# A change to a kernel

A Trainium2 kernel in raw Bass. Each change is traced through the code before it is run; then its result is given, and at the end why.

## The inputs

From the reference program:

~~~python
kernel_name = 'mk_conv_preact_d1_conv_nchw128_fff1d3'
_drawn_inputs = setup_inputs
def setup_inputs(seed: int = 0):
    np.random.seed(seed)
    _w = jnp.asarray
    def _rec_inputs():
        import jax
        import jax.numpy as jnp
        _gk = jax.random.key(seed)
        x = -0.0003972 + 0.9999 * jax.random.normal(jax.random.fold_in(_gk, 1), (64, 128, 64, 25), jnp.float32)
        return x
    x = _rec_inputs()
    def _L0_conv_setup():
        import jax, jax.numpy as jnp
        import numpy as np
        N_HEAD = 8
        key = jax.random.key(seed)
        ks = jax.random.split(key, 5)
        N, C, T, V = (64, 128, 64, 25)
        x = jax.random.normal(ks[0], (N, C, T, V), dtype=jnp.float32)
        Wa = jax.random.normal(ks[1], (C, C), dtype=jnp.float32) * (1.0 / np.sqrt(C))
        ba = jax.random.normal(ks[2], (C,), dtype=jnp.float32) * 0.01
        Wp = jax.random.normal(ks[3], (C, C), dtype=jnp.float32) * (1.0 / np.sqrt(C))
        bp = jax.random.normal(ks[4], (C,), dtype=jnp.float32) * 0.01
        temp = jnp.ones((N_HEAD, 1), dtype=jnp.float32)
        denom_bias = jnp.zeros((N_HEAD, 1, 1), dtype=jnp.float32)
        return {'x': x, 'Wa': Wa, 'ba': ba, 'Wp': Wp, 'bp': bp, 'temp': temp, 'denom_bias': denom_bias}
    _L0_conv_all = _L0_conv_setup()
    _L0_conv_in = {k: v for k, v in _L0_conv_all.items() if k in ('Wa', 'ba', 'Wp', 'bp', 'temp', 'denom_bias', )}
    del _L0_conv_all
    return {
        "x": x,
        "L0_conv_Wa": _L0_conv_in["Wa"],
        "L0_conv_ba": _L0_conv_in["ba"],
        "L0_conv_Wp": _L0_conv_in["Wp"],
        "L0_conv_bp": _L0_conv_in["bp"],
        "L0_conv_temp": _L0_conv_in["temp"],
        "L0_conv_denom_bias": _L0_conv_in["denom_bias"],
    }
def setup_inputs(seed=0):
    import zlib
    import numpy as np
    out = dict(_drawn_inputs(seed))
    spreads = {'L0_conv_temp': (1.0, 0.6), 'L0_conv_denom_bias': (0.0, 2.0)}
    factors = {'L0_conv_Wa': 25.622, 'L0_conv_ba': 200.0, 'L0_conv_Wp': 25.876, 'L0_conv_bp': 8.0}
    for name, (base, spread) in spreads.items():
        noise = np.random.default_rng([zlib.crc32(name.encode()), seed]).standard_normal(out[name].shape)
        drawn = base * np.exp(spread * noise) if base else spread * noise
        out[name] = jnp.asarray(drawn.astype(out[name].dtype))
    for name, factor in factors.items():
        out[name] = (out[name] * factor).astype(out[name].dtype)
    return out
~~~

## The kernel

This version passes the check below.

~~~python
import concourse.bass as bass
from concourse import mybir
from contextlib import ExitStack
N, C, T, V = 64, 128, 64, 25
TV = T * V
HEADS, GROUPS = 8, 32
HD = C // HEADS
BATCH, QUARTERS, EIGHTHS, PARTS = 2, 4, 8, 3
Q, EI = TV // QUARTERS, TV // EIGHTHS
HALF = TV // 2
RING = 8
STAT, WIDE, HEAD, SOFT, SCAN, PROJ, STORE = 0, 1, 2, 4, 5, 6, 7
SLOTS = N + STORE
GN_EPS, CUM_EPS, DENOM_MIN = 1e-5, 1e-8, 1e-12
FLOOR = 2.0 ** -64
LN_SCALE = 2.0 ** -32
MATRICES = ["ident", "group4", "mean_spread", "before", "same", "same_eps", "first_eps", "shift"]
BANK = 512
def pieces(lo, hi):
    out = []
    while lo < hi:
        end = min(hi, (lo // BANK + 1) * BANK)
        out.append((lo, end))
        lo = end
    return out
def conv_preact(nc, x, wa_t, wp_t, chan, rows, mats, sel, pick, group32, out):
    f32, bf16 = mybir.dt.float32, mybir.dt.bfloat16
    ALU, ACT, AX = mybir.AluOpType, mybir.ActivationFunctionType, mybir.AxisListType
    x_v = x.rearrange("n c t v -> n c (t v)")
    out_v = out.rearrange("n c t v -> n c (t v)")
    with ExitStack() as ctx:
        def sb(name, shape, dtype=f32):
            return ctx.enter_context(nc.sbuf_tensor(name, shape, dtype))
        def sem(name):
            return ctx.enter_context(nc.semaphore(name))
        xt = [sb(f"x{i}", [C, TV]) for i in range(RING)]
        wt = [sb(f"w{i}", [C, TV]) for i in range(RING)]
        wsq1 = [sb(f"wsq1_{i}", [C, TV]) for i in range(RING)]
        wsq = [sb(f"wsq{i}", [C, TV]) for i in range(2)]
        cum = [sb(f"cum{i}", [C, TV]) for i in range(2)]
        wa_sb, wp_sb = sb("wa", [C, C]), sb("wp", [C, C])
        wa_scaled = [sb(f"wa_scaled{i}", [C, C]) for i in range(2)]
        residual = [sb(f"residual{i}", [C, C]) for i in range(RING)]
        m_sb = sb("mats", [C, len(MATRICES), C])
        mat = {name: m_sb[:, i, :] for i, name in enumerate(MATRICES)}
        sel_f = sb("sel_f", [PARTS * 32, 2 * BATCH, C])
        sel_sb = sb("sel", [PARTS * 32, 2 * BATCH, C], bf16)
        pick_sb = sb("pick", [C, 2 * BATCH, 32])
        headw = sb("headw", [C, 2 * BATCH, 32])
        group_sb = sb("group32", [C, GROUPS])
        chan_sb = sb("chan", [C, 3])
        rows_sb = sb("rows", [C, 2 + EIGHTHS])
        c_row = sb("c_row", [C, 1])
        eps_gn = sb("eps_gn", [C, 1])
        gsum = sb("gsum", [C, RING])
        negm = sb("negm", [C, RING])
        ssq = sb("ssq", [C, RING])
        lvar = sb("lvar", [C, RING])
        rstd = sb("rstd", [C, RING])
        rstd1 = sb("rstd1", [C, RING])
        nmr = sb("nmr", [C, RING])
        bias_w = sb("bias_w", [C, RING])
        bias_o = sb("bias_o", [C, RING])
        E = sb("E", [C, EI])
        Ef = sb("Ef", [C, EI + 1])
        D = sb("D", [C, EI])
        spread_f = sb("spread_f", [C, 2, EI])
        rest = sb("rest", [C, 2, EI])
        parts = sb("parts", [C, PARTS, 2 * EI], bf16)
        stack = [sb(f"stack{i}", [PARTS * 32, QUARTERS, 2 * EI], bf16) for i in range(2)]
        rho, Nr = spread_f[:, 0, :], spread_f[:, 1, :]
        qmax, qmax8, rmax, ebias, esum = (sb("qmax", [C, 1]), sb("qmax8", [C, EIGHTHS]), sb("rmax", [C, 1]),
                                          sb("ebias", [C, 1]), sb("esum", [C, 1]))
        sums = sb("sums", [C, 2])
        nrs = sb("nrs", [C, 1])
        units = [ctx.enter_context(nc.psum_tensor(f"unit{i}", [C, 2 * BANK], f32)) for i in range(3)]
        head_ps = ctx.enter_context(nc.psum_tensor("head_ps", [C, BANK], f32))
        stat_ps = ctx.enter_context(nc.psum_tensor("stat_ps", [C, BANK], f32))
        W_UNITS, O_UNIT, R_UNITS, N_UNITS = (0, 1), 2, (0, 1), (0, 1)
        consts_loaded, setup_dve = sem("consts_loaded"), sem("setup_dve")
        x_loaded = [sem(f"x_loaded{i}") for i in range(RING)]
        stored = [sem(f"stored{i}") for i in range(RING)]
        gsum_ps, gsum_done, mean_ps, negm_done = sem("gsum_ps"), sem("gsum_done"), sem("mean_ps"), sem("negm_done")
        ssq_done, var_ps, lvar_done, rstd_done = sem("ssq_done"), sem("var_ps"), sem("lvar_done"), sem("rstd_done")
        nmr_done, bias_o_done, bias_ps, bias_w_done = (sem("nmr_done"), sem("bias_o_done"), sem("bias_ps"),
                                                       sem("bias_w_done"))
        wa_scaled_done, rstd1_done, residual_done = sem("wa_scaled_done"), sem("rstd1_done"), sem("residual_done")
        w_ps, wsq_done, w_done = sem("w_ps"), sem("wsq_done"), sem("w_done")
        cum_done, clamp_done, lncum_done, rcum_done = (sem("cum_done"), sem("clamp_done"), sem("lncum_done"),
                                                       sem("rcum_done"))
        wsq1_done, ratio_done, head_done = sem("wsq1_done"), sem("ratio_done"), sem("head_done")
        qmax_done, qmax8_done, qmax_ps, rmax_done, ebias_done = (sem("qmax_done"), sem("qmax8_done"), sem("qmax_ps"),
                                                                 sem("rmax_done"), sem("ebias_done"))
        e_done, floor_done, sums_ps, sums_done, d_done = (sem("e_done"), sem("floor_done"), sem("sums_ps"),
                                                          sem("sums_done"), sem("d_done"))
        prev_done, nrs_done, neg_done, re_done, rho_done, q_done, n_done = (sem("prev_done"), sem("nrs_done"), sem("neg_done"), sem("re_done"),
                                                                  sem("rho_done"), sem("q_done"), sem("n_done"))
        hi_done, rest_done, mid_done, lo_done = sem("hi_done"), sem("rest_done"), sem("mid_done"), sem("lo_done")
        stacked = [sem("stacked0"), sem("stacked1")]
        pool_passed, sp_passed = sem("pool_passed"), sem("sp_passed")
        rho_ps, g_done, lng_done, rg_done = sem("rho_ps"), sem("g_done"), sem("lng_done"), sem("rg_done")
        n_ps, wn_done, y_done, o_ps, o_done = sem("n_ps"), sem("wn_done"), sem("y_done"), sem("o_ps"), sem("o_done")
        loads = [(wa_sb, wa_t), (wp_sb, wp_t), (m_sb, mats), (sel_f, sel), (pick_sb, pick), (group_sb, group32),
                 (chan_sb, chan), (rows_sb, rows)]
        SETUP = 16 * len(loads)
        def halves(h):
            return slice(h * HALF, (h + 1) * HALF)
        def run_slots(eng, slot, last_turn=N // RING):
            for k in range(RING):
                slot(k, 0, k, lambda lag, k=k: k - lag >= 0)
            with eng.Fori(1, last_turn) as turn:
                for u in range(RING):
                    slot(turn * RING + u, turn, u, lambda lag: True)
            for k in range(last_turn * RING, SLOTS):
                slot(k, k // RING, k % RING, lambda lag, k=k: k - lag < N)
        def batches(turn, u):
            return turn * (RING // BATCH) + ((u - SOFT) // BATCH + 1)
        def softmax_slot(u, there):
            return u % BATCH == 0 and there(SOFT)
        block = ctx.enter_context(nc.Block())
        @block.sync
        def _(sp):
            for t, src in loads:
                sp.dma_start(t[:], src).then_inc(consts_loaded, 16)
            for n in range(RING):
                sp.dma_start(xt[n][:, :], x_v[n, :, :]).then_inc(x_loaded[n], 16)
            def slot(k, turn, u, there):
                if there(STORE):
                    up = (u - STORE) % RING
                    sp.wait_ge(o_done, 2 * (k - STORE) + 2)
                    if not isinstance(k, int) or k + 1 < N:
                        sp.dma_start(xt[up][:, :], x_v[k + 1, :, :]).then_inc(x_loaded[up], 16)
                    sp.dma_start(out_v[k - STORE, :, :], wt[up][:, :]).then_inc(stored[up], 16)
                if softmax_slot(u, there):
                    b1 = batches(turn, u)
                    at = (u // BATCH) % 2
                    if there(STORE):
                        sp.wait_ge(n_ps, 2 * (k - STORE) + 2)
                        sp.sem_inc(sp_passed, 1)
                    for p, done in enumerate((hi_done, mid_done, lo_done)):
                        sp.wait_ge(done, b1)
                        sp.sem_inc(sp_passed, 1)
                        for j in range(QUARTERS):
                            sp.dma_start(stack[at][32 * p:32 * p + 32, j, :],
                                         parts[32 * j:32 * j + 32, p, :]).then_inc(stacked[at], 16)
            run_slots(sp, slot, N // RING - 1)
            for u in range(RING):
                sp.wait_ge(stored[u], 16 * (N // RING))
        @block.tensor
        def _(pe):
            pe.wait_ge(consts_loaded, SETUP)
            pe.wait_ge(setup_dve, 4)
            def slot(k, turn, u, there):
                softmax = softmax_slot(u, there)
                b1 = batches(turn, u)
                def spread(lag, which, done_sem, unit_of, free):
                    s, at = (u - lag) % BATCH, ((u - lag + SOFT) // BATCH) % 2
                    rows_done = QUARTERS * PARTS * 16
                    pe.wait_ge(stacked[at], rows_done * (turn * (RING // BATCH // 2) + ((u - lag) // BATCH // 2 + 1)))
                    for h in range(2):
                        free(h)
                        for odd in range(2):
                            for j in (2 * h, 2 * h + 1):
                                start = (2 * (j % 2) + odd) * EI
                                for lo, hi in pieces(start, start + EI):
                                    src = which * EI + lo - start
                                    last = nc.tensor.matmul(units[unit_of[h]][:, lo:hi],
                                                            sel_sb[:, odd * BATCH + s, :],
                                                            stack[at][:, j, src:src + hi - lo], start=True,
                                                            stop=True, skip_group_check=True)
                        last.then_inc(done_sem, 1)
                def spread_n():
                    def free(h):
                        pe.wait_ge(g_done, 2 * (k - SCAN) + h + 1)
                    spread(SCAN, 1, n_ps, N_UNITS, free)
                def spread_rho():
                    def free(h):
                        if there(WIDE):
                            pe.wait_ge(w_done, 2 * (k - WIDE) + h + 1)
                        else:
                            pe.wait_ge(wn_done, 2 * (k - SCAN - 1) + h + 1)
                    spread(SCAN, 0, rho_ps, R_UNITS, free)
                def wide(h):
                    if h == 0:
                        pe.wait_ge(wa_scaled_done, k - WIDE + 1)
                    if True:
                        if there(SCAN + 1):
                            pe.wait_ge(wn_done, 2 * (k - SCAN - 1) + h + 1)
                        elif there(HEAD):
                            pe.wait_ge(w_done, 2 * (k - HEAD) + h + 1)
                        for lo, hi in pieces(0, HALF):
                            last = nc.tensor.matmul(units[W_UNITS[h]][:, lo:hi], wa_scaled[(u - WIDE) % 2][:, :],
                                                    xt[(u - WIDE) % RING][:, h * HALF + lo:h * HALF + hi],
                                                    start=True, stop=True)
                        last.then_inc(w_ps, 1)
                def project(h):
                    up = (u - PROJ) % RING
                    if h == 0:
                        pe.wait_ge(residual_done, k - PROJ + 1)
                    if h == 1 or there(PROJ + 1):
                        pe.wait_ge(o_done, 2 * (k - PROJ) + h)
                    cuts = pieces(0, HALF)
                    for lo, hi in cuts:
                        nc.tensor.matmul(units[O_UNIT][:, lo:hi], residual[up][:, :],
                                         xt[up][:, h * HALF + lo:h * HALF + hi], start=True, stop=False)
                    if h == 0:
                        pe.wait_ge(y_done, k - PROJ + 1)
                    for lo, hi in cuts:
                        last = nc.tensor.matmul(units[O_UNIT][:, lo:hi], wp_sb[:, :],
                                                wt[up][:, h * HALF + lo:h * HALF + hi], start=False, stop=True)
                    last.then_inc(o_ps, 1)
                def heads():
                    s = (u - HEAD) % BATCH
                    pe.wait_ge(ratio_done, k - HEAD + 1)
                    if s == 0 and there(SOFT):
                        pe.wait_ge(sums_done, b1)
                        pe.wait_ge(prev_done, b1)
                    for odd in range(2):
                        for j in range(QUARTERS):
                            at = (2 * j + odd) * EI
                            last = nc.tensor.matmul(head_ps[32 * j:32 * j + 32, 0:EI],
                                                    headw[:, odd * BATCH + s, :],
                                                    cum[(u - HEAD) % 2][:, at:at + EI],
                                                    start=(s == 0 and odd == 0), stop=(s == BATCH - 1 and odd == 1),
                                                    skip_group_check=True)
                    last.then_inc(head_done, 1)
                def row_max():
                    pe.wait_ge(qmax8_done, b1)
                    nc.tensor.matmul(head_ps[:, EI:EI + EIGHTHS], mat["same"], qmax8[:, :], start=True, stop=True,
                                     skip_group_check=True).then_inc(qmax_ps, 1)
                def row_sums():
                    pe.wait_ge(floor_done, b1)
                    col = head_ps[:, Q:Q + 1]
                    nc.tensor.matmul(col, mat["before"], esum[:, :], start=True, stop=False, skip_group_check=True)
                    nc.tensor.matmul(col, mat["same_eps"], esum[:, :], start=False, stop=True, skip_group_check=True)
                    nc.tensor.matmul(head_ps[:, Q + 1:Q + 2], mat["same"], esum[:, :], start=True, stop=True,
                                     skip_group_check=True)
                    col = head_ps[:, Q + 2:Q + 3]
                    nc.tensor.matmul(col, mat["shift"], Ef[:, EI:EI + 1], start=True, stop=False,
                                     skip_group_check=True)
                    nc.tensor.matmul(col, mat["first_eps"], esum[:, :], start=False, stop=True,
                                     skip_group_check=True).then_inc(sums_ps, 1)
                def group_sums():
                    pe.wait_ge(x_loaded[u], (turn + 1) * 16)
                    if there(STAT + 1):
                        pe.wait_ge(bias_w_done, k)
                    for j in range(QUARTERS):
                        last = nc.tensor.matmul(stat_ps[32 * j:32 * j + 32, 0:Q], group_sb[:, :],
                                                xt[u][:, j * Q:(j + 1) * Q], start=True, stop=True,
                                                skip_group_check=True)
                    last.then_inc(gsum_ps, 1)
                def group_mean():
                    pe.wait_ge(gsum_done, k + 1)
                    nc.tensor.matmul(stat_ps[:, Q:Q + 1], mat["mean_spread"], gsum[:, u:u + 1], start=True,
                                     stop=True, skip_group_check=True).then_inc(mean_ps, 1)
                def group_var():
                    pe.wait_ge(ssq_done, k + 1)
                    nc.tensor.matmul(stat_ps[:, Q + 1:Q + 2], mat["group4"], ssq[:, u:u + 1], start=True,
                                     stop=True, skip_group_check=True).then_inc(var_ps, 1)
                def bias():
                    pe.wait_ge(nmr_done, k + 1)
                    nc.tensor.matmul(stat_ps[:, Q + 2:Q + 3], wa_sb[:, :], nmr[:, u:u + 1], start=True, stop=True,
                                     skip_group_check=True).then_inc(bias_ps, 1)
                if there(STAT):
                    group_sums()
                if there(WIDE):
                    wide(0)
                if there(STAT):
                    group_mean()
                if there(WIDE):
                    wide(1)
                if softmax:
                    row_max()
                if there(PROJ):
                    project(0)
                if there(SCAN):
                    spread_rho()
                if there(STAT):
                    group_var()
                if there(PROJ):
                    project(1)
                if softmax:
                    row_sums()
                if there(STAT):
                    bias()
                if there(HEAD):
                    heads()
                if there(SCAN):
                    spread_n()
            run_slots(pe, slot)
        @block.scalar
        def _(act):
            act.preload_act_table_set("natural_log_exp_and_others")
            act.wait_ge(setup_dve, 4)
            def slot(k, turn, u, there):
                b1 = batches(turn, u)
                m, um = k - WIDE, (u - WIDE) % RING
                c = cum[(u - WIDE) % 2]
                g = wsq1[(u - SCAN) % RING]
                if there(WIDE):
                    act.wait_ge(bias_w_done, m + 1)
                    if there(WIDE + 2):
                        act.wait_ge(ratio_done, m - 1)
                    if there(WIDE + RING):
                        act.wait_ge(stored[um], 16 * (turn + (u - WIDE) // RING))
                    for h in range(2):
                        act.wait_ge(w_ps, 2 * m + h + 1)
                        ps = units[W_UNITS[h]][:, 0:HALF]
                        act.activation(wsq[um % 2][:, halves(h)], ps, ACT.Square,
                                       bias=bias_w[:, um:um + 1]).then_inc(wsq_done, 1)
                        act.activation(wt[um][:, halves(h)], ps, ACT.Identity,
                                       bias=bias_w[:, um:um + 1]).then_inc(w_done, 1)
                if softmax_slot(u, there):
                    act.wait_ge(ebias_done, b1)
                    act.activation(E[:, :], head_ps[:, 0:EI], ACT.Exp, bias=ebias[:, :],
                                   accum_out=esum[:, :]).then_inc(e_done, 1)
                if there(STAT):
                    act.wait_ge(negm_done, k + 1)
                    act.activation(wsq1[u][:, :], xt[u][:, :], ACT.Square, bias=negm[:, u:u + 1],
                                   accum_out=ssq[:, u:u + 1]).then_inc(ssq_done, 1)
                if there(WIDE):
                    act.wait_ge(clamp_done, m + 1)
                    act.activation(c[:, :], c[:, :], ACT.Ln).then_inc(lncum_done, 1)
                if there(STAT):
                    act.wait_ge(var_ps, k + 1)
                    act.activation(lvar[:, u:u + 1], stat_ps[:, Q + 1:Q + 2], ACT.Ln, bias=eps_gn[:, :],
                                   scale=1.0 / (C // GROUPS * TV)).then_inc(lvar_done, 1)
                    act.wait_ge(lvar_done, k + 1)
                    act.activation(rstd[:, u:u + 1], lvar[:, u:u + 1], ACT.Exp, scale=-0.5).then_inc(rstd_done, 1)
                if there(WIDE):
                    act.wait_ge(lncum_done, m + 1)
                    act.activation(c[:, :], c[:, :], ACT.Exp, scale=-1.0).then_inc(rcum_done, 1)
                if there(SCAN):
                    act.wait_ge(g_done, 2 * (k - SCAN) + 2)
                    act.activation(g[:, :], g[:, :], ACT.Ln, scale=LN_SCALE).then_inc(lng_done, 1)
                    act.wait_ge(lng_done, k - SCAN + 1)
                    act.activation(g[:, :], g[:, :], ACT.Exp, scale=-1.0).then_inc(rg_done, 1)
            run_slots(act, slot)
        @block.gpsimd
        def _(pool):
            pool.wait_ge(consts_loaded, SETUP)
            def slot(k, turn, u, there):
                b1 = batches(turn, u)
                if there(PROJ):
                    um = (u - PROJ) % RING
                    pool.wait_ge(rg_done, k - PROJ + 1)
                    pool.wait_ge(wn_done, 2 * (k - PROJ) + 2)
                    pool.tensor_tensor(wt[um][:, :], wt[um][:, :], wsq1[um][:, :], ALU.mult).then_inc(y_done, 1)
                if there(HEAD):
                    c, q = cum[(u - HEAD) % 2], wsq[(u - HEAD) % 2]
                    pool.wait_ge(rcum_done, k - HEAD + 1)
                    pool.tensor_tensor(c[:, :], c[:, :], q[:, :], ALU.mult).then_inc(ratio_done, 1)
                if there(WIDE):
                    um = (u - WIDE) % RING
                    pool.wait_ge(wsq_done, 2 * (k - WIDE) + 2)
                    pool.sem_inc(pool_passed, 1)
                    pool.tensor_scalar(wsq1[um][:, :], wsq[um % 2][:, :], 1.0, 1.0, ALU.add,
                                       ALU.mult).then_inc(wsq1_done, 1)
                if there(STAT):
                    pool.wait_ge(rstd_done, k + 1)
                    pool.sem_inc(pool_passed, 1)
                    pool.tensor_scalar(wa_scaled[u % 2][:, :], wa_sb[:, :], rstd[:, u:u + 1], 1.0, ALU.mult,
                                       ALU.mult).then_inc(wa_scaled_done, 1)
                    pool.tensor_scalar(rstd1[:, u:u + 1], rstd[:, u:u + 1], 1.0, 1.0, ALU.add,
                                       ALU.mult).then_inc(rstd1_done, 1)
                    pool.wait_ge(rstd1_done, k + 1)
                    pool.sem_inc(pool_passed, 1)
                    pool.tensor_scalar(residual[u][:, :], mat["ident"], rstd1[:, u:u + 1], 1.0, ALU.mult,
                                       ALU.mult).then_inc(residual_done, 1)
                if softmax_slot(u, there):
                    both = spread_f[:, :, :].rearrange("p a b -> p (a b)")
                    left = rest[:, :, :].rearrange("p a b -> p (a b)")
                    pool.wait_ge(hi_done, b1)
                    pool.tensor_tensor(left, both, parts[:, 0, :], ALU.subtract).then_inc(rest_done, 1)
                    pool.wait_ge(mid_done, b1)
                    pool.tensor_tensor(parts[:, 2, :], left, parts[:, 1, :], ALU.subtract).then_inc(lo_done, 1)
            run_slots(pool, slot)
        @block.vector
        def _(dve):
            dve.wait_ge(consts_loaded, SETUP)
            dve.memset(eps_gn[:, :], GN_EPS).then_inc(setup_dve, 1)
            dve.tensor_copy(sel_sb[:, :, :], sel_f[:, :, :]).then_inc(setup_dve, 1)
            dve.tensor_scalar(headw[:, :, :], pick_sb[:, :, :], chan_sb[:, 2:3], None, ALU.mult).then_inc(setup_dve, 1)
            dve.tensor_scalar(c_row[:, :], rows_sb[:, 1:2], float(HD), rows_sb[:, 0:1], ALU.mult,
                              ALU.mult).then_inc(setup_dve, 1)
            dve.wait_ge(setup_dve, 4)
            def slot(k, turn, u, there):
                softmax = softmax_slot(u, there)
                b1 = batches(turn, u)
                both = spread_f[:, :, :].rearrange("p a b -> p (a b)")
                left = rest[:, :, :].rearrange("p a b -> p (a b)")
                c = cum[(u - WIDE) % 2]
                def project(h, lag):
                    up = (u - lag) % RING
                    dve.wait_ge(o_ps, 2 * (k - lag) + h + 1)
                    dve.scalar_tensor_tensor(out=wt[up][:, halves(h)], in0=units[O_UNIT][:, 0:HALF],
                                             scalar=bias_o[:, up:up + 1], in1=xt[up][:, halves(h)], op0=ALU.add,
                                             op1=ALU.max).then_inc(o_done, 1)
                def times_n(h):
                    um = (u - SCAN) % RING
                    dve.wait_ge(n_ps, 2 * (k - SCAN) + h + 1)
                    dve.tensor_tensor(wt[um][:, halves(h)], units[N_UNITS[h]][:, 0:HALF], wt[um][:, halves(h)],
                                      ALU.mult).then_inc(wn_done, 1)
                def running_sum(h):
                    q = wsq[(u - WIDE) % 2]
                    dve.wait_ge(wsq_done, 2 * (k - WIDE) + h + 1)
                    if h:
                        dve.wait_ge(cum_done, 2 * (k - WIDE) + 1)
                    elif there(WIDE + 2):
                        dve.wait_ge(head_done, k - WIDE - 1)
                    dve.tensor_tensor_scan(c[:, halves(h)], q[:, halves(h)], q[:, halves(h)],
                                           c[:, HALF - 1:HALF] if h else 0.0, ALU.add,
                                           ALU.bypass).then_inc(cum_done, 1)
                def clamp():
                    dve.wait_ge(cum_done, 2 * (k - WIDE) + 2)
                    dve.tensor_scalar(c[:, :], c[:, :], DENOM_MIN, None, ALU.max).then_inc(clamp_done, 1)
                def scan(h):
                    m, g = k - SCAN, wsq1[(u - SCAN) % RING]
                    if h == 0:
                        dve.wait_ge(wsq1_done, m + 1)
                    dve.wait_ge(rho_ps, 2 * m + h + 1)
                    if h:
                        dve.wait_ge(g_done, 2 * m + 1)
                    dve.tensor_tensor_scan(g[:, halves(h)], units[R_UNITS[h]][:, 0:HALF], g[:, halves(h)],
                                           g[:, HALF - 1:HALF] if h else 1.0, ALU.mult, ALU.add).then_inc(g_done, 1)
                def group_sum():
                    dve.wait_ge(gsum_ps, k + 1)
                    dve.reduce_sum(gsum[:, u:u + 1], stat_ps[:, 0:Q], axis=AX.X).then_inc(gsum_done, 1)
                def group_mean():
                    dve.wait_ge(mean_ps, k + 1)
                    dve.tensor_scalar(negm[:, u:u + 1], stat_ps[:, Q:Q + 1], -1.0 / (C // GROUPS * TV), None,
                                      ALU.mult).then_inc(negm_done, 1)
                def shifts():
                    dve.wait_ge(rstd_done, k + 1)
                    dve.tensor_tensor(nmr[:, u:u + 1], negm[:, u:u + 1], rstd[:, u:u + 1], ALU.mult).then_inc(nmr_done, 1)
                    dve.wait_ge(nmr_done, k + 1)
                    dve.tensor_tensor(bias_o[:, u:u + 1], nmr[:, u:u + 1], chan_sb[:, 1:2],
                                      ALU.add).then_inc(bias_o_done, 1)
                def bias_of_w():
                    dve.wait_ge(bias_ps, k + 1)
                    dve.tensor_tensor(bias_w[:, u:u + 1], stat_ps[:, Q + 2:Q + 3], chan_sb[:, 0:1],
                                      ALU.add).then_inc(bias_w_done, 1)
                def soft_max():
                    dve.wait_ge(head_done, b1 * BATCH)
                    dve.reduce_max(qmax[:, :], head_ps[:, 0:EI], axis=AX.X).then_inc(qmax_done, 1)
                    dve.wait_ge(qmax_done, b1)
                    dve.tensor_scalar(qmax8[:, :], rows_sb[:, 2:2 + EIGHTHS], qmax[:, :], None,
                                      ALU.mult).then_inc(qmax8_done, 1)
                def soft_bias():
                    dve.wait_ge(qmax_ps, b1)
                    dve.reduce_max(rmax[:, :], head_ps[:, EI:EI + EIGHTHS], axis=AX.X).then_inc(rmax_done, 1)
                    dve.wait_ge(rmax_done, b1)
                    dve.scalar_tensor_tensor(out=ebias[:, :], in0=rmax[:, :], scalar=c_row[:, :], in1=c_row[:, :],
                                             op0=ALU.add, op1=ALU.subtract, reverse1=True).then_inc(ebias_done, 1)
                def soft_floor():
                    dve.wait_ge(e_done, b1)
                    dve.tensor_scalar(Ef[:, 1:EI + 1], E[:, :], FLOOR, None, ALU.max).then_inc(floor_done, 1)
                def soft_reciprocal():
                    dve.wait_ge(floor_done, b1)
                    dve.reciprocal(rho, Ef[:, 1:EI + 1]).then_inc(re_done, 1)
                    dve.tensor_scalar(Nr, E[:, :], 1.0 / FLOOR, 1.0, ALU.mult, ALU.min).then_inc(q_done, 1)
                def soft_sums():
                    dve.wait_ge(sums_ps, b1)
                    dve.tensor_copy(sums[:, :], head_ps[:, Q:Q + 2]).then_inc(sums_done, 1)
                    dve.tensor_copy(Ef[:, 0:1], head_ps[:, Q + 2:Q + 3]).then_inc(prev_done, 1)
                    dve.wait_ge(sums_done, b1)
                    dve.reciprocal(nrs[:, :], sums[:, 1:2]).then_inc(nrs_done, 1)
                    dve.tensor_tensor_scan(D[:, :], E[:, :], E[:, :], sums[:, 0:1], ALU.add,
                                           ALU.bypass).then_inc(d_done, 1)
                    dve.wait_ge(nrs_done, b1)
                    dve.tensor_scalar(nrs[:, :], nrs[:, :], -LN_SCALE, None, ALU.mult).then_inc(neg_done, 1)
                    dve.wait_ge(prev_done, b1)
                    dve.wait_ge(re_done, b1)
                    dve.tensor_tensor(rho, Ef[:, 0:EI], rho, ALU.mult).then_inc(rho_done, 1)
                    dve.wait_ge(neg_done, b1)
                    dve.wait_ge(d_done, b1)
                    dve.wait_ge(q_done, b1)
                    dve.scalar_tensor_tensor(out=Nr, in0=Nr, scalar=nrs[:, :], in1=D[:, :], op0=ALU.mult,
                                             op1=ALU.mult).then_inc(n_done, 1)
                def soft_hi():
                    dve.wait_ge(rho_done, b1)
                    dve.wait_ge(n_done, b1)
                    if there(SOFT + BATCH):
                        wait_parts(turn, u)
                    dve.tensor_copy(parts[:, 0, :], both).then_inc(hi_done, 1)
                def soft_mid():
                    dve.wait_ge(rest_done, b1)
                    dve.tensor_copy(parts[:, 1, :], left).then_inc(mid_done, 1)
                def wait_parts(turn, u):
                    last = (u // BATCH - 1) % 2
                    n = turn * (RING // BATCH // 2) + ((u - SOFT - BATCH) // BATCH // 2 + 1)
                    dve.wait_ge(stacked[last], QUARTERS * PARTS * 16 * n)
                if there(STAT):
                    group_sum()
                if softmax:
                    soft_max()
                if there(STORE):
                    project(1, STORE)
                if there(STAT):
                    group_mean()
                if there(WIDE):
                    running_sum(0)
                if softmax:
                    soft_bias()
                if there(WIDE):
                    running_sum(1)
                    clamp()
                if there(PROJ):
                    project(0, PROJ)
                if there(SCAN):
                    scan(0)
                    scan(1)
                if softmax:
                    soft_floor()
                    soft_reciprocal()
                if there(STAT):
                    shifts()
                if softmax:
                    soft_sums()
                    soft_hi()
                    soft_mid()
                if there(STAT):
                    bias_of_w()
                if there(SCAN):
                    times_n(0)
                    times_n(1)
            run_slots(dve, slot)
def kernel(**inputs):
    import numpy as np
    import concourse.bacc as bacc
    from concourse.bass_utils import run_bass_kernel_spmd
    f = np.float32
    c = np.arange(C)
    eighth, sample, head = c // (HEADS * BATCH), c // HEADS % BATCH, c % HEADS
    same = (sample[:, None] == sample) & (head[:, None] == head)
    made = {
        "ident": c[:, None] == c,
        "group4": c[:, None] // 4 == c // 4,
        "mean_spread": c[:, None] % 32 == c // 4,
        "before": same & (eighth[:, None] < eighth),
        "same": same,
        "same_eps": same * CUM_EPS,
        "first_eps": (same & (eighth[None, :] == 0)) * CUM_EPS,
        "shift": c[:, None] + HEADS * BATCH == c,
    }
    mats = np.stack([made[n].astype(f) for n in MATRICES], axis=1)
    r = np.arange(32)
    sel = np.zeros((PARTS * 32, 2 * BATCH, C), f)
    pick = np.zeros((C, 2 * BATCH, 32), f)
    for odd in range(2):
        for s in range(BATCH):
            mine = (r // (HEADS * BATCH) == odd) & (r // HEADS % BATCH == s)
            row_of = mine & (r % HEADS == c[:, None] // HD)
            pick[:, odd * BATCH + s, :] = row_of
            sel[:, odd * BATCH + s, :] = np.tile(row_of.T, (PARTS, 1))
    group32 = (c[:, None] // 4 == np.arange(GROUPS)).astype(f)
    temp = np.asarray(inputs["L0_conv_temp"]).reshape(HEADS)
    denom_bias = np.asarray(inputs["L0_conv_denom_bias"]).reshape(HEADS)
    chan = np.stack([np.asarray(inputs["L0_conv_ba"]), np.asarray(inputs["L0_conv_bp"]), np.repeat(temp, HD)], axis=1)
    rows = np.concatenate([np.tile(temp, C // HEADS)[:, None], np.tile(denom_bias, C // HEADS)[:, None],
                           (eighth[:, None] == np.arange(EIGHTHS)).astype(f)], axis=1)
    arrays = {
        "x": np.asarray(inputs["x"]),
        "wa_t": np.ascontiguousarray(np.asarray(inputs["L0_conv_Wa"]).T),
        "wp_t": np.ascontiguousarray(np.asarray(inputs["L0_conv_Wp"]).T),
        "chan": np.ascontiguousarray(chan), "rows": np.ascontiguousarray(rows), "mats": np.ascontiguousarray(mats),
        "sel": sel, "pick": pick, "group32": group32,
    }
    nc = bacc.Bacc("TRN2", target_bir_lowering=False, num_devices=1)
    args = [nc.dram_tensor(f"in_{n}", a.shape, mybir.dt.from_np(a.dtype), kind="ExternalInput").ap() for n, a in arrays.items()]
    args.append(nc.dram_tensor("out", (N, C, T, V), mybir.dt.float32, kind="ExternalOutput").ap())
    conv_preact(nc, *args)
    r = run_bass_kernel_spmd(nc, [{f"in_{n}": a for n, a in arrays.items()}], core_ids=[0])
    return r.results[0]["out"]
~~~

## The check

Each version is built for the chip and then run in the instruction-level simulator with its race detector on. The run must end, and the outputs must be finite and agree with the reference within bounds. A version can fail by a data race, a semaphore race, a deadlock, NaN or inf, wrong values, a read of memory that it has not written, or a refusal by the build. The simulator fills memory that was never written with NaN and refuses most reads of bytes that still belong to an earlier tile. The race detector takes semaphore waits and drains, with what follows from them, as order. Queue order serves between TensorE's matmuls and transposes, except in the row-tile case below; on another engine it does not order a compute instruction's write after an earlier compute instruction's read, whatever the distance. It also counts as data races, when nothing orders them, two engines on one PSUM bank and 32-partition quadrant, reads included; two matmuls from different row tiles of one tiling mode into one bank and quadrant; and two Pool instructions in which different Q7 cores both read or both write the same 16 partitions, the cores being counted from each operand's start partition. A wait on an engine's compute instruction covers its earlier compute instructions. Most reads of SBUF or PSUM bytes last written under another tensor's name are refused, padding included.

## Change 1, to the kernel above

~~~diff
--- before.py
+++ after.py
@@ -43,8 +43,8 @@
         residual = [sb(f"residual{i}", [C, C]) for i in range(RING)]
         m_sb = sb("mats", [C, len(MATRICES), C])
         mat = {name: m_sb[:, i, :] for i, name in enumerate(MATRICES)}
-        sel_f = sb("sel_f", [PARTS * 32, 2 * BATCH, C])
-        sel_sb = sb("sel", [PARTS * 32, 2 * BATCH, C], bf16)
+        sel_f = sb("sel_f", [C, 4 * BATCH, C])
+        sel_sb = sb("sel", [C, 4 * BATCH, C], bf16)
         pick_sb = sb("pick", [C, 2 * BATCH, 32])
         headw = sb("headw", [C, 2 * BATCH, 32])
         group_sb = sb("group32", [C, GROUPS])
@@ -66,8 +66,7 @@
         D = sb("D", [C, EI])
         spread_f = sb("spread_f", [C, 2, EI])
         rest = sb("rest", [C, 2, EI])
-        parts = sb("parts", [C, PARTS, 2 * EI], bf16)
-        stack = [sb(f"stack{i}", [PARTS * 32, QUARTERS, 2 * EI], bf16) for i in range(2)]
+        parts = [sb(f"parts{i}", [C, PARTS, 2 * EI], bf16) for i in range(2)]
         rho, Nr = spread_f[:, 0, :], spread_f[:, 1, :]
         qmax, qmax8, rmax, ebias, esum = (sb("qmax", [C, 1]), sb("qmax8", [C, EIGHTHS]), sb("rmax", [C, 1]),
                                           sb("ebias", [C, 1]), sb("esum", [C, 1]))
@@ -76,7 +75,6 @@
         units = [ctx.enter_context(nc.psum_tensor(f"unit{i}", [C, 2 * BANK], f32)) for i in range(3)]
         head_ps = ctx.enter_context(nc.psum_tensor("head_ps", [C, BANK], f32))
         stat_ps = ctx.enter_context(nc.psum_tensor("stat_ps", [C, BANK], f32))
-        W_UNITS, O_UNIT, R_UNITS, N_UNITS = (0, 1), 2, (0, 1), (0, 1)
         consts_loaded, setup_dve = sem("consts_loaded"), sem("setup_dve")
         x_loaded = [sem(f"x_loaded{i}") for i in range(RING)]
         stored = [sem(f"stored{i}") for i in range(RING)]
@@ -96,8 +94,7 @@
         prev_done, nrs_done, neg_done, re_done, rho_done, q_done, n_done = (sem("prev_done"), sem("nrs_done"), sem("neg_done"), sem("re_done"),
                                                                   sem("rho_done"), sem("q_done"), sem("n_done"))
         hi_done, rest_done, mid_done, lo_done = sem("hi_done"), sem("rest_done"), sem("mid_done"), sem("lo_done")
-        stacked = [sem("stacked0"), sem("stacked1")]
-        pool_passed, sp_passed = sem("pool_passed"), sem("sp_passed")
+        pool_passed = sem("pool_passed")
         rho_ps, g_done, lng_done, rg_done = sem("rho_ps"), sem("g_done"), sem("lng_done"), sem("rg_done")
         n_ps, wn_done, y_done, o_ps, o_done = sem("n_ps"), sem("wn_done"), sem("y_done"), sem("o_ps"), sem("o_done")
         loads = [(wa_sb, wa_t), (wp_sb, wp_t), (m_sb, mats), (sel_f, sel), (pick_sb, pick), (group_sb, group32),
@@ -131,18 +128,6 @@
                     if not isinstance(k, int) or k + 1 < N:
                         sp.dma_start(xt[up][:, :], x_v[k + 1, :, :]).then_inc(x_loaded[up], 16)
                     sp.dma_start(out_v[k - STORE, :, :], wt[up][:, :]).then_inc(stored[up], 16)
-                if softmax_slot(u, there):
-                    b1 = batches(turn, u)
-                    at = (u // BATCH) % 2
-                    if there(STORE):
-                        sp.wait_ge(n_ps, 2 * (k - STORE) + 2)
-                        sp.sem_inc(sp_passed, 1)
-                    for p, done in enumerate((hi_done, mid_done, lo_done)):
-                        sp.wait_ge(done, b1)
-                        sp.sem_inc(sp_passed, 1)
-                        for j in range(QUARTERS):
-                            sp.dma_start(stack[at][32 * p:32 * p + 32, j, :],
-                                         parts[32 * j:32 * j + 32, p, :]).then_inc(stacked[at], 16)
             run_slots(sp, slot, N // RING - 1)
             for u in range(RING):
                 sp.wait_ge(stored[u], 16 * (N // RING))
@@ -153,33 +138,44 @@
             def slot(k, turn, u, there):
                 softmax = softmax_slot(u, there)
                 b1 = batches(turn, u)
-                def spread(lag, which, done_sem, unit_of, free):
-                    s, at = (u - lag) % BATCH, ((u - lag + SOFT) // BATCH) % 2
-                    rows_done = QUARTERS * PARTS * 16
-                    pe.wait_ge(stacked[at], rows_done * (turn * (RING // BATCH // 2) + ((u - lag) // BATCH // 2 + 1)))
+                def spread(lag, which, done_sem, free):
+                    s, at = (u - lag) % BATCH, ((u - lag) // BATCH) % 2
+                    pe.wait_ge(lo_done, turn * (RING // BATCH) + ((u - lag) // BATCH + 1))
+                    def spread_piece(h, i, lo, hi, to, one_tile=True):
+                        j, odd = 2 * h + i // 2, i % 2
+                        row = slice(32 * j, 32 * j + 32) if one_tile else slice(0, C)
+                        one_hot = odd * BATCH + s if one_tile else (2 + h) * BATCH + s
+                        for p in range(PARTS):
+                            yield nc.tensor.matmul(units[h][:, to:to + hi - lo], sel_sb[row, one_hot, :],
+                                                   parts[at][row, p, which * EI + lo:which * EI + hi],
+                                                   start=p == 0, stop=p == PARTS - 1, skip_group_check=True)
+                    def side_by_side(one, other):
+                        for _, last in zip(one, other):
+                            pass
+                        return last
                     for h in range(2):
                         free(h)
-                        for odd in range(2):
-                            for j in (2 * h, 2 * h + 1):
-                                start = (2 * (j % 2) + odd) * EI
-                                for lo, hi in pieces(start, start + EI):
-                                    src = which * EI + lo - start
-                                    last = nc.tensor.matmul(units[unit_of[h]][:, lo:hi],
-                                                            sel_sb[:, odd * BATCH + s, :],
-                                                            stack[at][:, j, src:src + hi - lo], start=True,
-                                                            stop=True, skip_group_check=True)
+                        if which == 1:
+                            side_by_side(spread_piece(h, 0, 0, EI, 0), spread_piece(h, 2, 0, EI, BANK))
+                            last = side_by_side(spread_piece(h, 1, 0, EI, EI), spread_piece(h, 3, 0, EI, BANK + EI))
+                        else:
+                            cut = BANK - 2 * EI
+                            side_by_side(spread_piece(h, 0, 0, EI, 0), spread_piece(h, 3, 0, EI, 3 * EI))
+                            side_by_side(spread_piece(h, 1, 0, EI, EI), spread_piece(h, 2, cut, EI, BANK))
+                            for last in spread_piece(h, 2, 0, cut, 2 * EI, one_tile=False):
+                                pass
                         last.then_inc(done_sem, 1)
                 def spread_n():
                     def free(h):
                         pe.wait_ge(g_done, 2 * (k - SCAN) + h + 1)
-                    spread(SCAN, 1, n_ps, N_UNITS, free)
+                    spread(SCAN, 1, n_ps, free)
                 def spread_rho():
                     def free(h):
                         if there(WIDE):
                             pe.wait_ge(w_done, 2 * (k - WIDE) + h + 1)
                         else:
                             pe.wait_ge(wn_done, 2 * (k - SCAN - 1) + h + 1)
-                    spread(SCAN, 0, rho_ps, R_UNITS, free)
+                    spread(SCAN, 0, rho_ps, free)
                 def wide(h):
                     if h == 0:
                         pe.wait_ge(wa_scaled_done, k - WIDE + 1)
@@ -189,7 +185,7 @@
                         elif there(HEAD):
                             pe.wait_ge(w_done, 2 * (k - HEAD) + h + 1)
                         for lo, hi in pieces(0, HALF):
-                            last = nc.tensor.matmul(units[W_UNITS[h]][:, lo:hi], wa_scaled[(u - WIDE) % 2][:, :],
+                            last = nc.tensor.matmul(units[h][:, lo:hi], wa_scaled[(u - WIDE) % 2][:, :],
                                                     xt[(u - WIDE) % RING][:, h * HALF + lo:h * HALF + hi],
                                                     start=True, stop=True)
                         last.then_inc(w_ps, 1)
@@ -201,12 +197,12 @@
                         pe.wait_ge(o_done, 2 * (k - PROJ) + h)
                     cuts = pieces(0, HALF)
                     for lo, hi in cuts:
-                        nc.tensor.matmul(units[O_UNIT][:, lo:hi], residual[up][:, :],
+                        nc.tensor.matmul(units[2][:, lo:hi], residual[up][:, :],
                                          xt[up][:, h * HALF + lo:h * HALF + hi], start=True, stop=False)
                     if h == 0:
                         pe.wait_ge(y_done, k - PROJ + 1)
                     for lo, hi in cuts:
-                        last = nc.tensor.matmul(units[O_UNIT][:, lo:hi], wp_sb[:, :],
+                        last = nc.tensor.matmul(units[2][:, lo:hi], wp_sb[:, :],
                                                 wt[up][:, h * HALF + lo:h * HALF + hi], start=False, stop=True)
                     last.then_inc(o_ps, 1)
                 def heads():
@@ -305,7 +301,7 @@
                         act.wait_ge(stored[um], 16 * (turn + (u - WIDE) // RING))
                     for h in range(2):
                         act.wait_ge(w_ps, 2 * m + h + 1)
-                        ps = units[W_UNITS[h]][:, 0:HALF]
+                        ps = units[h][:, 0:HALF]
                         act.activation(wsq[um % 2][:, halves(h)], ps, ACT.Square,
                                        bias=bias_w[:, um:um + 1]).then_inc(wsq_done, 1)
                         act.activation(wt[um][:, halves(h)], ps, ACT.Identity,
@@ -370,10 +366,11 @@
                 if softmax_slot(u, there):
                     both = spread_f[:, :, :].rearrange("p a b -> p (a b)")
                     left = rest[:, :, :].rearrange("p a b -> p (a b)")
+                    part = parts[(u - SOFT) // BATCH % 2]
                     pool.wait_ge(hi_done, b1)
-                    pool.tensor_tensor(left, both, parts[:, 0, :], ALU.subtract).then_inc(rest_done, 1)
+                    pool.tensor_tensor(left, both, part[:, 0, :], ALU.subtract).then_inc(rest_done, 1)
                     pool.wait_ge(mid_done, b1)
-                    pool.tensor_tensor(parts[:, 2, :], left, parts[:, 1, :], ALU.subtract).then_inc(lo_done, 1)
+                    pool.tensor_tensor(part[:, 2, :], left, part[:, 1, :], ALU.subtract).then_inc(lo_done, 1)
             run_slots(pool, slot)
         @block.vector
         def _(dve):
@@ -390,17 +387,19 @@
                 both = spread_f[:, :, :].rearrange("p a b -> p (a b)")
                 left = rest[:, :, :].rearrange("p a b -> p (a b)")
                 c = cum[(u - WIDE) % 2]
+                part = parts[(u - SOFT) // BATCH % 2]
                 def project(h, lag):
                     up = (u - lag) % RING
                     dve.wait_ge(o_ps, 2 * (k - lag) + h + 1)
-                    dve.scalar_tensor_tensor(out=wt[up][:, halves(h)], in0=units[O_UNIT][:, 0:HALF],
+                    dve.scalar_tensor_tensor(out=wt[up][:, halves(h)], in0=units[2][:, 0:HALF],
                                              scalar=bias_o[:, up:up + 1], in1=xt[up][:, halves(h)], op0=ALU.add,
                                              op1=ALU.max).then_inc(o_done, 1)
                 def times_n(h):
                     um = (u - SCAN) % RING
                     dve.wait_ge(n_ps, 2 * (k - SCAN) + h + 1)
-                    dve.tensor_tensor(wt[um][:, halves(h)], units[N_UNITS[h]][:, 0:HALF], wt[um][:, halves(h)],
-                                      ALU.mult).then_inc(wn_done, 1)
+                    n_half = units[h][:, :].rearrange("p (b q) -> p b q", b=2)[:, :, 0:Q]
+                    w_half = wt[um][:, halves(h)].rearrange("p (b q) -> p b q", b=2)
+                    dve.tensor_tensor(w_half, n_half, w_half, ALU.mult).then_inc(wn_done, 1)
                 def running_sum(h):
                     q = wsq[(u - WIDE) % 2]
                     dve.wait_ge(wsq_done, 2 * (k - WIDE) + h + 1)
@@ -421,7 +420,7 @@
                     dve.wait_ge(rho_ps, 2 * m + h + 1)
                     if h:
                         dve.wait_ge(g_done, 2 * m + 1)
-                    dve.tensor_tensor_scan(g[:, halves(h)], units[R_UNITS[h]][:, 0:HALF], g[:, halves(h)],
+                    dve.tensor_tensor_scan(g[:, halves(h)], units[h][:, 0:HALF], g[:, halves(h)],
                                            g[:, HALF - 1:HALF] if h else 1.0, ALU.mult, ALU.add).then_inc(g_done, 1)
                 def group_sum():
                     dve.wait_ge(gsum_ps, k + 1)
@@ -480,16 +479,12 @@
                 def soft_hi():
                     dve.wait_ge(rho_done, b1)
                     dve.wait_ge(n_done, b1)
-                    if there(SOFT + BATCH):
-                        wait_parts(turn, u)
-                    dve.tensor_copy(parts[:, 0, :], both).then_inc(hi_done, 1)
+                    if there(SOFT + 2 * BATCH):
+                        dve.wait_ge(n_ps, 2 * (k - SCAN - 1))
+                    dve.tensor_copy(part[:, 0, :], both).then_inc(hi_done, 1)
                 def soft_mid():
                     dve.wait_ge(rest_done, b1)
-                    dve.tensor_copy(parts[:, 1, :], left).then_inc(mid_done, 1)
-                def wait_parts(turn, u):
-                    last = (u // BATCH - 1) % 2
-                    n = turn * (RING // BATCH // 2) + ((u - SOFT - BATCH) // BATCH // 2 + 1)
-                    dve.wait_ge(stacked[last], QUARTERS * PARTS * 16 * n)
+                    dve.tensor_copy(part[:, 1, :], left).then_inc(mid_done, 1)
                 if there(STAT):
                     group_sum()
                 if softmax:
@@ -545,14 +540,18 @@
     }
     mats = np.stack([made[n].astype(f) for n in MATRICES], axis=1)
     r = np.arange(32)
-    sel = np.zeros((PARTS * 32, 2 * BATCH, C), f)
+    sel = np.zeros((C, 4 * BATCH, C), f)
     pick = np.zeros((C, 2 * BATCH, 32), f)
     for odd in range(2):
         for s in range(BATCH):
             mine = (r // (HEADS * BATCH) == odd) & (r // HEADS % BATCH == s)
             row_of = mine & (r % HEADS == c[:, None] // HD)
             pick[:, odd * BATCH + s, :] = row_of
-            sel[:, odd * BATCH + s, :] = np.tile(row_of.T, (PARTS, 1))
+            sel[:, odd * BATCH + s, :] = np.tile(row_of.T, (QUARTERS, 1))
+    for half in range(2):
+        for s in range(BATCH):
+            mine = (eighth == 4 * half + 2) & (sample == s)
+            sel[:, (2 + half) * BATCH + s, :] = mine[:, None] & (head[:, None] == c // HD)
     group32 = (c[:, None] // 4 == np.arange(GROUPS)).astype(f)
     temp = np.asarray(inputs["L0_conv_temp"]).reshape(HEADS)
     denom_bias = np.asarray(inputs["L0_conv_denom_bias"]).reshape(HEADS)
~~~

### Trace

1. Hunks in order.
- `sel_f`, `sel_sb` grow to [128, 8, 128].
- `stack` goes; `parts` becomes two buffers [128, 3, 400] bf16.
- The unit constants are inlined (0, 1, 2).
- `stacked` and `sp_passed` go.
- The SP restacking block goes, with its waits on `n_ps`, `hi_done`, `mid_done`, `lo_done`.
- `spread` waits on `lo_done` and reads `parts[at]` directly: three accumulating matmuls per piece, K=32 row tiles, interleaved in pairs.
- `wide`, `project`, ACT `ps`, `scan`: renames only.
- Pool and DVE use `part = parts[(u - SOFT) // BATCH % 2]`.
- `times_n` reads unit h as [128, 2, 400] with step 512.
- `soft_hi` waits `n_ps >= 2*(k-6)`; `wait_parts` goes.
- Host: `sel` tiled four times, entries 4..7 added.

2. Constants: Q=400, EI=200, HALF=800, BANK=512, `cut`=112. Unit h holds two banks, A (columns 0:512) and B (512:1024). SBUF per partition: `sel_f` 2→4 KiB, `sel_sb` 1→2 KiB, `parts` +2400 B, `stack` −6400 B; a net fall.

3. Buffer index and `lo_done` count. The softmax slot k (even, k≥4) handles batch b=(k-4)/2, b1=b+1, and writes `parts[b%2]` (RING/BATCH=4 is even, so u suffices; u=0 gives -4//2%2=0, k=8, b=2). `spread` at slot k serves sample m=k-5, `at`=(m//2)%2. k=5: waits `lo_done`≥1, at=0. k=8 (turn 1, u=0): 4+(-5//2+1)=2, m=3, at=-3%2=1. k=68 (turn 8, u=4): 32+(-1+1)=32, the last batch. `lo_done` follows Pool's wait on `mid_done`, which covers the earlier DVE copy of part 0, so all three parts are written before the read.

4. Reuse of `parts`. At slot k, DVE overwrites the buffer of batch b-2, samples k-8 and k-7. The last reader is `spread_n` of sample k-7, after which `n_ps` = 2(k-7)+2 = 2(k-6). That equals the wait `2 * (k - SCAN - 1)`. `there(SOFT + 2 * BATCH)` first holds at k=8: `n_ps`≥4, samples 0 and 1. A wait on that matmul covers the earlier ones. Part 1 follows on DVE behind the wait; Pool's write of part 2 follows `hi_done`. Pool's own reads of batch b-2's parts precede `rest_done` and `lo_done`; PE waited on `lo_done` before raising `n_ps`, so DVE's wait inherits them.

5. What did `wait_parts` also carry? It gave DVE knowledge of Pool's `lo_done` of the previous batch. Pool's second subtract of batch b-1 reads `left`; DVE only reads `left`. DVE writes `spread_f` (`rho`, `Nr`), which Pool read before `rest_done`, and `soft_mid` waited on that in slot k-2. Pool rewrites `left` after `hi_done` b1, which covers DVE's `soft_mid` read. Pool's write of `left` against Pool's own earlier read in the `lo_done` instruction: `hi_done` b1 follows DVE's `n_ps` waits in `times_n` of slot k-1, whose `spread` for sample k-6 waited `lo_done`≥b1-1. At k=6: slot 5's `times_n` waits `n_ps`≥1, behind `lo_done`≥1. Ordered.

6. SP's lost waits guarded only the DMAs from `parts` into `stack`. The stores keep `o_done`.

7. Row tiles in the N spread (`which == 1`). For h: pieces i=0,1 have j=2h and write A 0:200, 200:400; i=2,3 have j=2h+1 and write B 512:712, 712:912. One row tile per bank. Previous writers of these banks are the rho spread, ordered by `pe.wait_ge(g_done, ...)` through `rho_ps` and the DVE scan. The next writer `wide` waits `wn_done`.

8. Row tiles in the rho spread. Piece 0 (j=2h) → A 0:200; piece 3 (j=2h+1) → 600:800 in B; piece 1 (j=2h) → A 200:400; piece 2 columns 112:200 (j=2h+1) → B 512:600; piece 2 columns 0:112 → A 400:512 with `one_tile=False`, all 128 rows. Among the 32-row matmuls each bank again sees one row tile. Does the full-row matmul into A conflict with the tile-2h matmuls into A? The Trainium skill, "PSUM — Partial Sum Buffer", states that the collision was measured for writes from different row tiles of one tiling mode; the check carries the same qualifier. The full-row matmul is a 128-row mode, the others a 32-row mode, so queue order applies. The skill does not say more on mixing modes; this stays the least certain point. Before the spread, `free(h)` waits `w_done`, or `wn_done` in the tail (k=65: 2·59+h+1, the previous sample's `times_n`).

9. Does h=0 conflict with h=1? They use `units[0]` and `units[1]`, distinct banks. `project` in `units[2]`, `heads` and `row_sums` in `head_ps` touch other banks.

10. Written-bits. The same skill page states that a first matmul clears the bits of its whole bank on the quadrants it writes, so two open groups that both begin with `start=True` must not share one bank and quadrant. Each `side_by_side` pair has one group in A and one in B. `zip` draws one, other, alternately three times; the fourth draw ends `one` with no matmul, so all six are issued and `last` is the final matmul of `other`. Each group finishes before the next `start=True` in its bank; data of finished groups stays. In rho, `last` is the third full-row matmul, and matmuls complete in program order by the Trainium skill, "TensorE: Matmul & The Clock Gate".

11. Operand legality. `sel_sb[row, one_hot, :]` and `parts[at][row, p, ...]` both start at partition 32j (0, 32, 64, 96), both bf16, output 128 partitions fp32, at most 200 columns inside one bank. The moving start for piece 2 is column 112, element aligned. Start 96 is among the legal tile positions; how the builder handles it is not printed.

12. Values. Row r of quadrant j is eighth 2j+odd, sample s, head r%8. `np.tile(row_of.T, (4, 1))` is [128,128] and repeats the selector in each quadrant, filling entries 0..3. Entry (2+h)·2+s selects `eighth == 4*half + 2`; piece i=2 of h is j=2h+1, odd 0, eighth 4h+2. It matches, and zero rows multiply finite, written `parts` rows, since DVE and Pool write all 128 partitions. Rho layout: eighths at 0, 200, 400 (112 + 88 columns), 600: contiguous 0:800 as `scan` reads. hi+mid+lo are now summed in fp32 PSUM rather than over K.

13. `times_n`. `n_half` covers 0:400 and 512:912, all written by the N spread; `w_half` is the half split in 400s, so bank A pairs with eighths 4h, 4h+1 and bank B with 4h+2, 4h+3. The step 512 lies within the tensor's 1024-column row; one PSUM input only; shapes [128, 2, 400] agree.

14. Deadlock? PE's `spread_rho` at slot k waits `lo_done` of slot k-1 or k-2; Pool's step needs `hi_done`, `mid_done` from DVE in that earlier slot, which need PE's `row_sums` of that slot. DVE's new wait needs PE slot k-2. All point backwards. Each semaphore has one incrementing engine.

15. Weighing. No certain fault turned up. The riskiest new access is the full-row matmul into bank A behind tile-2h matmuls; `row = ... slice(0, C)` under `one_tile=False` puts it outside the 32-row mode. Next is the overwrite of `part`, closed by `dve.wait_ge(n_ps, 2 * (k - SCAN - 1))`. The version is expected to pass; a race report on bank A is the chief remaining risk.

Verdict before the run: it passes the check (chance of passing: 72 in 100).

### Result

The version passed the check.

## Why change 1 passed

A near version failed with a data race:

~~~text
PsumBankConflict: PSUM bank conflict (core 0): PE WRITE(unit0) and the earlier PE WRITE(unit0) both use PSUM bank 0, partitions 0-31, and nothing orders them: the earlier instruction is PE instruction #95 and engine PE is only synchronized with PE instructions through #87. PSUM collision: two Tensor Engine matmuls from different row tiles (stationary operands at SBUF partitions 0 and 32, tiling mode 32x128) write the same PSUM bank quadrant (partitions 0-127 and 0-127) without ordering. The PE array runs different row tiles of one tiling mode concurrently; on trn2 this is NRT error 1004 (PSUM_COLLISION) at 4 or more fp32 columns per matmul and silently wrong sums at 1-2 columns.
[cut]
~~~

From that version to this one (the hunks that bear on the fault; 7 others are left out):

~~~diff
--- before.py
+++ after.py
@@ -44,6 +44,6 @@
         m_sb = sb("mats", [C, len(MATRICES), C])
         mat = {name: m_sb[:, i, :] for i, name in enumerate(MATRICES)}
-        sel_f = sb("sel_f", [C, 2 * BATCH, C])
-        sel_sb = sb("sel", [C, 2 * BATCH, C], bf16)
+        sel_f = sb("sel_f", [C, 4 * BATCH, C])
+        sel_sb = sb("sel", [C, 4 * BATCH, C], bf16)
         pick_sb = sb("pick", [C, 2 * BATCH, 32])
         headw = sb("headw", [C, 2 * BATCH, 32])
@@ -140,26 +139,35 @@
                 softmax = softmax_slot(u, there)
                 b1 = batches(turn, u)
-                def spread(lag, which, done_sem, unit_of, free):
+                def spread(lag, which, done_sem, free):
                     s, at = (u - lag) % BATCH, ((u - lag) // BATCH) % 2
                     pe.wait_ge(lo_done, turn * (RING // BATCH) + ((u - lag) // BATCH + 1))
+                    def spread_piece(h, i, lo, hi, to, one_tile=True):
+                        j, odd = 2 * h + i // 2, i % 2
+                        row = slice(32 * j, 32 * j + 32) if one_tile else slice(0, C)
+                        one_hot = odd * BATCH + s if one_tile else (2 + h) * BATCH + s
+                        for p in range(PARTS):
+                            yield nc.tensor.matmul(units[h][:, to:to + hi - lo], sel_sb[row, one_hot, :],
+                                                   parts[at][row, p, which * EI + lo:which * EI + hi],
+                                                   start=p == 0, stop=p == PARTS - 1, skip_group_check=True)
+                    def side_by_side(one, other):
+                        for _, last in zip(one, other):
+                            pass
+                        return last
                     for h in range(2):
                         free(h)
-                        start = [i * EI for i in range(4)]
-                        for pair in (((0, start[0], start[1]), (3, start[3], HALF)), ((2, start[2], BANK),),
-                                     ((2, BANK, start[3]), (1, start[1], start[2]))):
-                            for p in range(PARTS):
-                                for i, lo, hi in pair:
-                                    j, odd = 2 * h + i // 2, i % 2
-                                    src = which * EI + lo - start[i]
-                                    last = nc.tensor.matmul(units[unit_of[h]][:, lo:hi],
-                                                            sel_sb[32 * j:32 * j + 32, odd * BATCH + s, :],
-                                                            parts[at][32 * j:32 * j + 32, p, src:src + hi - lo],
-                                                            start=p == 0, stop=p == PARTS - 1,
-                                                            skip_group_check=True)
+                        if which == 1:
+                            side_by_side(spread_piece(h, 0, 0, EI, 0), spread_piece(h, 2, 0, EI, BANK))
+                            last = side_by_side(spread_piece(h, 1, 0, EI, EI), spread_piece(h, 3, 0, EI, BANK + EI))
+                        else:
+                            cut = BANK - 2 * EI
+                            side_by_side(spread_piece(h, 0, 0, EI, 0), spread_piece(h, 3, 0, EI, 3 * EI))
+                            side_by_side(spread_piece(h, 1, 0, EI, EI), spread_piece(h, 2, cut, EI, BANK))
+                            for last in spread_piece(h, 2, 0, cut, 2 * EI, one_tile=False):
+                                pass
                         last.then_inc(done_sem, 1)
                 def spread_n():
                     def free(h):
                         pe.wait_ge(g_done, 2 * (k - SCAN) + h + 1)
-                    spread(SCAN, 1, n_ps, N_UNITS, free)
+                    spread(SCAN, 1, n_ps, free)
                 def spread_rho():
                     def free(h):
@@ -390,6 +398,7 @@
                     um = (u - SCAN) % RING
                     dve.wait_ge(n_ps, 2 * (k - SCAN) + h + 1)
-                    dve.tensor_tensor(wt[um][:, halves(h)], units[N_UNITS[h]][:, 0:HALF], wt[um][:, halves(h)],
-                                      ALU.mult).then_inc(wn_done, 1)
+                    n_half = units[h][:, :].rearrange("p (b q) -> p b q", b=2)[:, :, 0:Q]
+                    w_half = wt[um][:, halves(h)].rearrange("p (b q) -> p b q", b=2)
+                    dve.tensor_tensor(w_half, n_half, w_half, ALU.mult).then_inc(wn_done, 1)
                 def running_sum(h):
                     q = wsq[(u - WIDE) % 2]
@@ -532,5 +541,5 @@
     mats = np.stack([made[n].astype(f) for n in MATRICES], axis=1)
     r = np.arange(32)
-    sel = np.zeros((C, 2 * BATCH, C), f)
+    sel = np.zeros((C, 4 * BATCH, C), f)
     pick = np.zeros((C, 2 * BATCH, 32), f)
     for odd in range(2):
@@ -540,4 +549,8 @@
             pick[:, odd * BATCH + s, :] = row_of
             sel[:, odd * BATCH + s, :] = np.tile(row_of.T, (QUARTERS, 1))
+    for half in range(2):
+        for s in range(BATCH):
+            mine = (eighth == 4 * half + 2) & (sample == s)
+            sel[:, (2 + half) * BATCH + s, :] = mine[:, None] & (head[:, None] == c // HD)
     group32 = (c[:, None] // 4 == np.arange(GROUPS)).astype(f)
     temp = np.asarray(inputs["L0_conv_temp"]).reshape(HEADS)
~~~

The risk lies in `spread`, where 32-row matmuls now read `parts[at]` at partition 32j. The deciding rule comes from the check and the message, and the Trainium skill, "PSUM — Partial Sum Buffer", agrees: different row tiles of one tiling mode must not write one bank and quadrant unordered.

In the near version, `((2, start[2], BANK),)` sent piece 2 (for h=0, j=1, partition 32) to columns 400:512 of bank 0, after piece 0 (j=0, partition 0) wrote 0:200 there. That is the pair named: `unit0`, bank 0, stationary operands at partitions 0 and 32, mode 32x128. Counting the matmuls in PE order, #87 is the last of `wide(0)` in slot 5, which the wait on `w_done` covers, and #95 is the third matmul of piece 0 in the first rho spread. The passing kernel before the change started every `sel_sb` operand at partition 0, one row tile.

This version keeps tile 2h in the first bank and tile 2h+1 in the second. The N spread writes pieces 2 and 3 at `BANK` and `BANK + EI`, and `n_half` reads with step 512. The rho spread must stay contiguous for `scan`, so its 112 straddling columns use `one_tile=False`: `slice(0, C)` and selector `(2 + h) * BATCH + s`, outside the 32-row mode.

The simulator accepts that mix of modes in one bank. It was not run on a chip.

The trace in hindsight. Step 8 decided it: it placed each 32-row tile in one bank and put the `one_tile=False` matmul outside the 32-row mode, exactly the place where the near version failed. Steps 7 and 13 closed the N layout. The pass settles, for the checker only, the doubt in steps 8 and 15 on mixed modes in the first bank. Step 11 rested on unprinted builder handling of start partition 96; the build accepted it. Step 5's order through `n_ps` and `lo_done` drew no race report.

To carry over. When a change moves matmul operands to 32-row slices at different start partitions, list the bank that each piece writes, including any piece that crosses a 512-column boundary, and check that no bank and quadrant takes two row tiles of one tiling mode without a wait that covers the earlier matmul, or an explicit drain, between them.
